# Ordering of the tensor engine's accesses to the shared `misc` PSUM bank in a hand-synchronised DLRM/CIN tower kernel

A Trainium2 kernel in raw Bass, reviewed for correctness before it was run.

## The reference

~~~python
import numpy as np
import jax
import jax.numpy as jnp
def _softmax(x, axis=-1):
    return jax.nn.softmax(x, axis=axis)
def _gelu(x):
    return jax.nn.gelu(x, approximate=True)
def _silu(x):
    return jax.nn.silu(x)
def _sigmoid(x):
    return jax.nn.sigmoid(x)
def _layernorm(x, axis=-1, eps=1e-05):
    m = jnp.mean(x, axis=axis, keepdims=True)
    v = jnp.var(x, axis=axis, keepdims=True)
    return (x - m) / jnp.sqrt(v + eps)
def _scatter_add(tgt, idx, src, axis=0):
    return tgt.at[idx].add(src)
def _segment_sum(src, seg, n):
    return jax.ops.segment_sum(src, seg, n)
kernel_name = 'mk_dlrm_tower_d1_rec_r8_ad249d'
def setup_inputs(seed: int=0):
    np.random.seed(seed)
    _w = jnp.asarray
    def _rec_inputs():
        import jax
        import jax.numpy as jnp
        _tk = jax.random.key(seed)
        dense_ctx = jax.random.normal(jax.random.fold_in(_tk, 190), (512, 16), jnp.float32)
        ids = jnp.stack([jax.random.randint(jax.random.fold_in(_tk, 200 + f), (512,), 0, v, jnp.int32) for f, v in enumerate([1000, 1250, 1250, 1250, 12500, 12500, 125000, 1000, 1000, 12500, 125000, 1000, 1250, 12500, 1000, 12500, 1000, 12500, 12500, 1000, 125000, 1000, 12500, 125000, 1000, 125000, 12500, 125000, 125000, 1250, 125000, 1000, 1000, 1000, 12500, 12500, 125000, 125000, 12500])], axis=1)
        tbl_0 = 0.05 * jax.random.normal(jax.random.fold_in(_tk, 500 + 0), (1000, 16), jnp.float32)
        tbl_1 = 0.05 * jax.random.normal(jax.random.fold_in(_tk, 500 + 1), (1250, 16), jnp.float32)
        tbl_2 = 0.05 * jax.random.normal(jax.random.fold_in(_tk, 500 + 2), (1250, 16), jnp.float32)
        tbl_3 = 0.05 * jax.random.normal(jax.random.fold_in(_tk, 500 + 3), (1250, 16), jnp.float32)
        tbl_4 = 0.05 * jax.random.normal(jax.random.fold_in(_tk, 500 + 4), (12500, 16), jnp.float32)
        tbl_5 = 0.05 * jax.random.normal(jax.random.fold_in(_tk, 500 + 5), (12500, 16), jnp.float32)
        tbl_6 = 0.05 * jax.random.normal(jax.random.fold_in(_tk, 500 + 6), (125000, 16), jnp.float32)
        tbl_7 = 0.05 * jax.random.normal(jax.random.fold_in(_tk, 500 + 7), (1000, 16), jnp.float32)
        tbl_8 = 0.05 * jax.random.normal(jax.random.fold_in(_tk, 500 + 8), (1000, 16), jnp.float32)
        tbl_9 = 0.05 * jax.random.normal(jax.random.fold_in(_tk, 500 + 9), (12500, 16), jnp.float32)
        tbl_10 = 0.05 * jax.random.normal(jax.random.fold_in(_tk, 500 + 10), (125000, 16), jnp.float32)
        tbl_11 = 0.05 * jax.random.normal(jax.random.fold_in(_tk, 500 + 11), (1000, 16), jnp.float32)
        tbl_12 = 0.05 * jax.random.normal(jax.random.fold_in(_tk, 500 + 12), (1250, 16), jnp.float32)
        tbl_13 = 0.05 * jax.random.normal(jax.random.fold_in(_tk, 500 + 13), (12500, 16), jnp.float32)
        tbl_14 = 0.05 * jax.random.normal(jax.random.fold_in(_tk, 500 + 14), (1000, 16), jnp.float32)
        tbl_15 = 0.05 * jax.random.normal(jax.random.fold_in(_tk, 500 + 15), (12500, 16), jnp.float32)
        tbl_16 = 0.05 * jax.random.normal(jax.random.fold_in(_tk, 500 + 16), (1000, 16), jnp.float32)
        tbl_17 = 0.05 * jax.random.normal(jax.random.fold_in(_tk, 500 + 17), (12500, 16), jnp.float32)
        tbl_18 = 0.05 * jax.random.normal(jax.random.fold_in(_tk, 500 + 18), (12500, 16), jnp.float32)
        tbl_19 = 0.05 * jax.random.normal(jax.random.fold_in(_tk, 500 + 19), (1000, 16), jnp.float32)
        tbl_20 = 0.05 * jax.random.normal(jax.random.fold_in(_tk, 500 + 20), (125000, 16), jnp.float32)
        tbl_21 = 0.05 * jax.random.normal(jax.random.fold_in(_tk, 500 + 21), (1000, 16), jnp.float32)
        tbl_22 = 0.05 * jax.random.normal(jax.random.fold_in(_tk, 500 + 22), (12500, 16), jnp.float32)
        tbl_23 = 0.05 * jax.random.normal(jax.random.fold_in(_tk, 500 + 23), (125000, 16), jnp.float32)
        tbl_24 = 0.05 * jax.random.normal(jax.random.fold_in(_tk, 500 + 24), (1000, 16), jnp.float32)
        tbl_25 = 0.05 * jax.random.normal(jax.random.fold_in(_tk, 500 + 25), (125000, 16), jnp.float32)
        tbl_26 = 0.05 * jax.random.normal(jax.random.fold_in(_tk, 500 + 26), (12500, 16), jnp.float32)
        tbl_27 = 0.05 * jax.random.normal(jax.random.fold_in(_tk, 500 + 27), (125000, 16), jnp.float32)
        tbl_28 = 0.05 * jax.random.normal(jax.random.fold_in(_tk, 500 + 28), (125000, 16), jnp.float32)
        tbl_29 = 0.05 * jax.random.normal(jax.random.fold_in(_tk, 500 + 29), (1250, 16), jnp.float32)
        tbl_30 = 0.05 * jax.random.normal(jax.random.fold_in(_tk, 500 + 30), (125000, 16), jnp.float32)
        tbl_31 = 0.05 * jax.random.normal(jax.random.fold_in(_tk, 500 + 31), (1000, 16), jnp.float32)
        tbl_32 = 0.05 * jax.random.normal(jax.random.fold_in(_tk, 500 + 32), (1000, 16), jnp.float32)
        tbl_33 = 0.05 * jax.random.normal(jax.random.fold_in(_tk, 500 + 33), (1000, 16), jnp.float32)
        tbl_34 = 0.05 * jax.random.normal(jax.random.fold_in(_tk, 500 + 34), (12500, 16), jnp.float32)
        tbl_35 = 0.05 * jax.random.normal(jax.random.fold_in(_tk, 500 + 35), (12500, 16), jnp.float32)
        tbl_36 = 0.05 * jax.random.normal(jax.random.fold_in(_tk, 500 + 36), (125000, 16), jnp.float32)
        tbl_37 = 0.05 * jax.random.normal(jax.random.fold_in(_tk, 500 + 37), (125000, 16), jnp.float32)
        tbl_38 = 0.05 * jax.random.normal(jax.random.fold_in(_tk, 500 + 38), (12500, 16), jnp.float32)
        _rk = jax.random.fold_in(_tk, 7)
        W_top1 = 0.05 * jax.random.normal(jax.random.fold_in(_tk, 801), (400, 512), jnp.float32)
        W_top2 = 0.0441942 * jax.random.normal(jax.random.fold_in(_tk, 802), (512, 256), jnp.float32)
        W_top3 = 0.0625 * jax.random.normal(jax.random.fold_in(_tk, 803), (256, 1), jnp.float32)
        b_top1 = jnp.zeros((512,), jnp.float32)
        b_top2 = jnp.zeros((256,), jnp.float32)
        return (dense_ctx, ids, tbl_0, tbl_1, tbl_2, tbl_3, tbl_4, tbl_5, tbl_6, tbl_7, tbl_8, tbl_9, tbl_10, tbl_11, tbl_12, tbl_13, tbl_14, tbl_15, tbl_16, tbl_17, tbl_18, tbl_19, tbl_20, tbl_21, tbl_22, tbl_23, tbl_24, tbl_25, tbl_26, tbl_27, tbl_28, tbl_29, tbl_30, tbl_31, tbl_32, tbl_33, tbl_34, tbl_35, tbl_36, tbl_37, tbl_38, W_top1, b_top1, W_top2, b_top2, W_top3)
    dense_ctx, ids, tbl_0, tbl_1, tbl_2, tbl_3, tbl_4, tbl_5, tbl_6, tbl_7, tbl_8, tbl_9, tbl_10, tbl_11, tbl_12, tbl_13, tbl_14, tbl_15, tbl_16, tbl_17, tbl_18, tbl_19, tbl_20, tbl_21, tbl_22, tbl_23, tbl_24, tbl_25, tbl_26, tbl_27, tbl_28, tbl_29, tbl_30, tbl_31, tbl_32, tbl_33, tbl_34, tbl_35, tbl_36, tbl_37, tbl_38, W_top1, b_top1, W_top2, b_top2, W_top3 = _rec_inputs()
    def _L0_rec_setup():
        import jax, jax.numpy as jnp
        import numpy as np
        B, F0, D = (256, 39, 16)
        CROSS = [128, 128, 128]
        key = jax.random.key(seed)
        k0, k1, k2, k3 = jax.random.split(key, 4)
        inputs = jax.random.normal(k0, (B, F0, D), dtype=jnp.float32)
        f0 = jax.random.normal(k1, (F0 * F0, CROSS[0]), dtype=jnp.float32) * 0.05
        f1 = jax.random.normal(k2, (CROSS[0] * F0, CROSS[1]), dtype=jnp.float32) * 0.05
        f2 = jax.random.normal(k3, (CROSS[1] * F0, CROSS[2]), dtype=jnp.float32) * 0.05
        return {'inputs': inputs, 'f0': f0, 'f1': f1, 'f2': f2}
    _L0_rec_all = _L0_rec_setup()
    _L0_rec_in = {k: v for k, v in _L0_rec_all.items() if k in ('f0', 'f1', 'f2')}
    del _L0_rec_all
    return {'dense_ctx': dense_ctx, 'ids': ids, 'tbl_0': tbl_0, 'tbl_1': tbl_1, 'tbl_2': tbl_2, 'tbl_3': tbl_3, 'tbl_4': tbl_4, 'tbl_5': tbl_5, 'tbl_6': tbl_6, 'tbl_7': tbl_7, 'tbl_8': tbl_8, 'tbl_9': tbl_9, 'tbl_10': tbl_10, 'tbl_11': tbl_11, 'tbl_12': tbl_12, 'tbl_13': tbl_13, 'tbl_14': tbl_14, 'tbl_15': tbl_15, 'tbl_16': tbl_16, 'tbl_17': tbl_17, 'tbl_18': tbl_18, 'tbl_19': tbl_19, 'tbl_20': tbl_20, 'tbl_21': tbl_21, 'tbl_22': tbl_22, 'tbl_23': tbl_23, 'tbl_24': tbl_24, 'tbl_25': tbl_25, 'tbl_26': tbl_26, 'tbl_27': tbl_27, 'tbl_28': tbl_28, 'tbl_29': tbl_29, 'tbl_30': tbl_30, 'tbl_31': tbl_31, 'tbl_32': tbl_32, 'tbl_33': tbl_33, 'tbl_34': tbl_34, 'tbl_35': tbl_35, 'tbl_36': tbl_36, 'tbl_37': tbl_37, 'tbl_38': tbl_38, 'W_top1': W_top1, 'b_top1': b_top1, 'W_top2': W_top2, 'b_top2': b_top2, 'W_top3': W_top3, 'L0_rec_f0': _L0_rec_in['f0'], 'L0_rec_f1': _L0_rec_in['f1'], 'L0_rec_f2': _L0_rec_in['f2']}
def reference(dense_ctx, ids, tbl_0, tbl_1, tbl_2, tbl_3, tbl_4, tbl_5, tbl_6, tbl_7, tbl_8, tbl_9, tbl_10, tbl_11, tbl_12, tbl_13, tbl_14, tbl_15, tbl_16, tbl_17, tbl_18, tbl_19, tbl_20, tbl_21, tbl_22, tbl_23, tbl_24, tbl_25, tbl_26, tbl_27, tbl_28, tbl_29, tbl_30, tbl_31, tbl_32, tbl_33, tbl_34, tbl_35, tbl_36, tbl_37, tbl_38, W_top1, b_top1, W_top2, b_top2, W_top3, L0_rec_f0, L0_rec_f1, L0_rec_f2):
    import jax
    import jax.numpy as jnp
    def _L0_rec_ref(inputs, f0, f1, f2):
        import jax, jax.numpy as jnp
        import numpy as np
        B, F0, D = (256, 39, 16)
        CROSS = [128, 128, 128]
        filters = [f0, f1, f2]
        x0 = inputs
        xk = inputs
        outs = []
        for W in filters:
            b, f, d = x0.shape
            g = xk.shape[1]
            z = jnp.einsum('bfd,bgd->bfgd', x0, xk).reshape(b, f * g, d)
            cur = jnp.einsum('bpd,pm->bmd', z, W)
            outs.append(cur)
            xk = cur
        result = jnp.concatenate(outs, axis=1)
        return jnp.sum(result, axis=-1)
    e = jnp.stack([tbl_0[ids[:, 0]], tbl_1[ids[:, 1]], tbl_2[ids[:, 2]], tbl_3[ids[:, 3]], tbl_4[ids[:, 4]], tbl_5[ids[:, 5]], tbl_6[ids[:, 6]], tbl_7[ids[:, 7]], tbl_8[ids[:, 8]], tbl_9[ids[:, 9]], tbl_10[ids[:, 10]], tbl_11[ids[:, 11]], tbl_12[ids[:, 12]], tbl_13[ids[:, 13]], tbl_14[ids[:, 14]], tbl_15[ids[:, 15]], tbl_16[ids[:, 16]], tbl_17[ids[:, 17]], tbl_18[ids[:, 18]], tbl_19[ids[:, 19]], tbl_20[ids[:, 20]], tbl_21[ids[:, 21]], tbl_22[ids[:, 22]], tbl_23[ids[:, 23]], tbl_24[ids[:, 24]], tbl_25[ids[:, 25]], tbl_26[ids[:, 26]], tbl_27[ids[:, 27]], tbl_28[ids[:, 28]], tbl_29[ids[:, 29]], tbl_30[ids[:, 30]], tbl_31[ids[:, 31]], tbl_32[ids[:, 32]], tbl_33[ids[:, 33]], tbl_34[ids[:, 34]], tbl_35[ids[:, 35]], tbl_36[ids[:, 36]], tbl_37[ids[:, 37]], tbl_38[ids[:, 38]]], axis=1)
    z = _L0_rec_ref(e, L0_rec_f0, L0_rec_f1, L0_rec_f2)
    z = z.reshape(z.shape[0], -1)
    h = jnp.concatenate([z, dense_ctx], axis=1)
    h = jnp.maximum(h @ W_top1 + b_top1, 0.0)
    h = jnp.maximum(h @ W_top2 + b_top2, 0.0)
    y = h @ W_top3
    return y
_drawn_inputs = setup_inputs
def setup_inputs(seed=0):
    import zlib
    import numpy as np
    out = dict(_drawn_inputs(seed))
    spreads = {'b_top1': (0.0, 0.586), 'b_top2': (0.0, 0.1)}
    factors = {'tbl_0': 4.465,
     'tbl_1': 5.157,
     'tbl_2': 4.69,
     'tbl_3': 4.831,
     'tbl_4': 4.785,
     'tbl_5': 4.99,
     'tbl_6': 4.453,
     'tbl_7': 4.655,
     'tbl_8': 5.021,
     'tbl_9': 4.594,
     'tbl_10': 4.89,
     'tbl_11': 4.736,
     'tbl_12': 4.361,
     'tbl_13': 4.266,
     'tbl_14': 4.722,
     'tbl_15': 4.883,
     'tbl_16': 5.204,
     'tbl_17': 4.89,
     'tbl_18': 5.016,
     'tbl_19': 4.581,
     'tbl_20': 5.102,
     'tbl_21': 4.823,
     'tbl_22': 4.381,
     'tbl_23': 5.137,
     'tbl_24': 4.33,
     'tbl_25': 4.488,
     'tbl_26': 4.835,
     'tbl_27': 4.767,
     'tbl_28': 4.489,
     'tbl_29': 4.806,
     'tbl_30': 5.005,
     'tbl_31': 4.52,
     'tbl_32': 4.811,
     'tbl_33': 4.824,
     'tbl_34': 4.534,
     'tbl_35': 4.757,
     'tbl_36': 4.97,
     'tbl_37': 4.886,
     'tbl_38': 5.263,
     'L0_rec_f1': 5.247,
     'L0_rec_f2': 8.0}
    for name, (base, spread) in spreads.items():
        noise = np.random.default_rng([zlib.crc32(name.encode()), seed]).standard_normal(out[name].shape)
        drawn = base * np.exp(spread * noise) if base else spread * noise
        out[name] = jnp.asarray(drawn.astype(out[name].dtype))
    for name, factor in factors.items():
        out[name] = (out[name] * factor).astype(out[name].dtype)
    return out
~~~

## The kernel before

This version failed with a data race:

~~~text
PsumBankConflict: PSUM bank conflict (core 0): PE WRITE(misc) and the earlier Activation READ(misc) both use PSUM bank 7, partitions 0-31, and nothing orders them: the earlier instruction is Activation instruction #49 and engine PE is only synchronized with Activation instructions through #48. Two engines may not access one 2048-byte PSUM bank within the same 32-partition quadrant at the same time, reads included and whether or not their bytes overlap (here partitions 0-127 on Activation and 0-127 on PE): the bank is one single-ported RAM per partition and the hardware does not arbitrate. On trn2 the NEFF runs to completion and NRT reports TRAINIUM_NC_ERROR_TYPE_PSUM_COLLISION (NRT_EXEC_COMPLETED_WITH_ERR, code 1004), a colliding read can return corrupted data and a colliding Activation or DVE write is mostly dropped; measured for every pairing of a PE write, an Activation read or write and a DVE read or write in one block, clean across quadrants and across banks. Order the two with a semaphore wait, or put them on different banks. (neuron-cc's scheduler fences such pairs, in a pass concourse does not run; Tile serializes the accesses to each PSUM bank.)
Prior Instruction I-5886 : ACT TensorCopy wait:S[g_ready]>=1 out=[dt.float32@g_sum_set:[[5120, 128], [128, 40], [1, 8]]] in=[dt.float32@misc_set:[[512, 128], [1, 40], [40, 8]]]  update:S[g_kept]++1
[cut]
~~~

~~~python
from contextlib import ExitStack
import concourse.bass as bass
import numpy as np
from concourse import mybir
F32 = mybir.dt.float32
F32R = mybir.dt.float32r
I32 = mybir.dt.int32
ALU = mybir.AluOpType
ACT = mybir.ActivationFunctionType
AX_X = mybir.AxisListType.X
P = 128
BATCH = 512
FIELDS = 39
D = 16
MAPS = 128
CB = 32
CHUNKS = BATCH // CB
N = CB * D
SHIFTS = (FIELDS + 1) // 2
PER_TILE = 3
T0 = -(-SHIFTS // PER_TILE)
SB = 8
SUBS = CB // SB
FG = FIELDS + 1
H1, H2 = 512, 256
QUARTERS = BATCH // P
PER_QUARTER = CHUNKS // QUARTERS
AT_ONCE = P // CB
GATHERS = -(-FIELDS // AT_ONCE)
E_SLOTS = 4
AHEAD = 3 * GATHERS
GATHERS_IN_SUB = [3, 3, 3, 1]
PIECES = [[0], [1]] + [[c, c + 1] for c in range(2, CHUNKS, 2)]
PIECE_OF = {c: i for i, piece in enumerate(PIECES) for c in piece}
X_SLOTS = 4
PER_STRIP = 4
STRIPS = -(-FIELDS // PER_STRIP)
SLOTS = SUBS * STRIPS
Y_BANKS = 5
BY_ACT = (0, 3, 5, 8)
BY_DVE = tuple(g for g in range(STRIPS) if g not in BY_ACT)
PRODUCTS = 3
def strip_fields(g):
    return range(PER_STRIP * g, min(PER_STRIP * g + PER_STRIP, FIELDS))
SCALED = sum(len(strip_fields(g)) for g in BY_DVE)
FILL_AT = [2, 6]
KEEP_FILL_AT = [3, 7]
DENSE_AT = 2
KEEP_DENSE_AT = 4
PRODUCT0_AT = [8, 11, 14, 17, 20, 23, 26]
LAYER0_AT = [14, 17, 20, 23, 26, 29, 31]
X1_HIGH_AT = 31
X1_LOW_AT = 32
SUM_X1_AT = 34
TURN_X0_AT = 24
KEEP_X0_T_AT = 26
SUMS_AT = [19, 29, 39, SLOTS + 9]
KEEP_SUMS_AT = [at + 1 for at in SUMS_AT]
DIAGONAL_AT = [5, 13, 22, 35]
LAYER2_AT = 13
KEEP_OUT1_AT = 12
KEEP_OUT2_AT = 18
def fills(piece):
    return len(PIECES[piece])
def fills_before(piece):
    return sum(fills(i) for i in range(piece))
def tile_shifts(t):
    return range(PER_TILE * t, min(PER_TILE * t + PER_TILE, SHIFTS))
def tile_rows(t):
    return FIELDS * len(tile_shifts(t))
def build_program(nc, a):
    with ExitStack() as ctx:
        def sb(name, shape, dt=F32):
            return ctx.enter_context(nc.sbuf_tensor(name, shape, dt))
        def bank(name, shape, dt=F32):
            return ctx.enter_context(nc.psum_tensor(name, shape, dt))
        def sem(name):
            return ctx.enter_context(nc.semaphore(name))
        ident = sb("ident", [P, P])
        mask = sb("mask", [P, SB])
        w0 = sb("w0", [PER_TILE * FIELDS, T0, MAPS])
        w1_hi = sb("w1_hi", [P, FIELDS, MAPS], F32R)
        w1_lo = sb("w1_lo", [P, FIELDS, MAPS], F32R)
        w2 = sb("w2", [P, FIELDS, MAPS])
        ids = sb("ids_sb", [P, CHUNKS, GATHERS], I32)
        first_row = sb("first_row_sb", [P, GATHERS], I32)
        rows = sb("rows", [P, CHUNKS, GATHERS], I32)
        found = sb("found", [P, E_SLOTS, GATHERS, D])
        emb = sb("emb", [2 * CB, 2, 2 * FIELDS, D])
        x0 = sb("x0", [2 * FIELDS, X_SLOTS * SUBS, D, SB])
        x0_thrice = sb("x0_thrice", [PER_TILE * FIELDS, 2, N])
        shifted = sb("shifted", [P, T0, N])
        z0 = sb("z0", [PER_TILE * FIELDS, 2, N])
        x1_hi = sb("x1_hi", [MAPS, 2, N], F32R)
        x1_lo = sb("x1_lo", [MAPS, 2, N], F32R)
        x0_t = sb("x0_t", [P, 2, SUBS, FIELDS])
        x0_diag = sb("x0_diag", [P, SUBS, SB, FG])
        first = sb("first", [P, 2, PER_STRIP, MAPS])
        scaled = sb("scaled", [P, 2, PER_STRIP, MAPS])
        added = sb("added", [P, 2, PER_STRIP, MAPS])
        product = sb("product", [P, PRODUCTS, PER_STRIP, MAPS])
        x2_t = sb("x2_t", [P, SUBS, MAPS])
        g_sum = sb("g_sum", [MAPS, FG, P])
        out0 = sb("out0", [MAPS, BATCH])
        out1 = sb("out1", [MAPS, BATCH])
        out2 = sb("out2", [MAPS, BATCH])
        dense = sb("dense_sb", [P, QUARTERS, D])
        dense_t = sb("dense_t", [D, BATCH])
        bias1 = sb("bias1", [P, H1 // P])
        bias2 = sb("bias2", [P, H2 // P])
        wt1 = sb("wt1", [P, 3, H1])
        wt1_dense = sb("wt1_dense", [D, H1])
        wt2 = sb("wt2", [P, H1 // P, H2])
        wt3 = sb("wt3", [P, H2 // P])
        w1_raw = g_sum[:, 0:FIELDS, :]
        w0_mirror = added[0:PER_TILE * FIELDS, :, :, :].rearrange("p u j m -> p (u j) m")[:, 0:T0, :]
        h1 = shifted[:, 0:H1 // P, :]
        h2 = product[:, 0:H2 // P, :, :].rearrange("p k j m -> p k (j m)")
        y = first[0:1, 0, :, :].rearrange("p j m -> p (j m)")
        strip = bank("strip", [P, Y_BANKS, PER_STRIP, MAPS])
        acc0 = bank("acc0", [MAPS, N])
        turned = bank("turned", [P, N])
        misc = bank("misc", [P, N])
        sums = misc[:, 0:SB * FG]
        x0_t_bank = misc[:, SB * FG:SB * FG + SUBS * FIELDS].rearrange("p (s f) -> p s f", s=SUBS)
        acc2 = turned[:, 0:P]
        strip_flat = strip[:, :, :, :].rearrange("p y j m -> p y (j m)")
        h1_bank = [acc0[:], strip_flat[:, 0, :], strip_flat[:, 1, :], strip_flat[:, 2, :]]
        h2_bank = [strip_flat[:, 3, :], strip_flat[:, 4, :]]
        y_bank = misc[0:1, :]
        ids_in = sem("ids_in")
        ident_in = sem("ident_in")
        mask_in = sem("mask_in")
        w0_in = sem("w0_in")
        w1_in = sem("w1_in")
        w2_in = sem("w2_in")
        dense_in = sem("dense_in")
        wt1_in = sem("wt1_in")
        wt2_in = sem("wt2_in")
        small_in = sem("small_in")
        rows_ready = sem("rows_ready")
        gathered = [sem(f"gathered_{e}") for e in range(E_SLOTS)]
        laid = [sem(f"laid_{e}") for e in range(E_SLOTS)]
        x0_filled = sem("x0_filled")
        x0_kept = sem("x0_kept")
        thrice_in = [sem(f"thrice_in_{k}") for k in range(2)]
        shifted_in = [sem(f"shifted_in_{t}") for t in range(T0)]
        w0_ready = sem("w0_ready")
        w1_hi_ready = sem("w1_hi_ready")
        w1_lo_ready = sem("w1_lo_ready")
        mask_set = sem("mask_set")
        dense_turned = sem("dense_turned")
        dense_kept = sem("dense_kept")
        z0_ready = sem("z0_ready")
        l0_step = sem("l0_step")
        x1_hi_ready = sem("x1_hi_ready")
        x1_lo_ready = sem("x1_lo_ready")
        out0_ready = sem("out0_ready")
        x0_t_turned = sem("x0_t_turned")
        x0_t_ready = sem("x0_t_ready")
        strip_ready = sem("strip_ready")
        scale_step = sem("scale_step")
        product_step = sem("product_step")
        add_step = sem("add_step")
        sum_step = sem("sum_step")
        x2_t_ready = sem("x2_t_ready")
        diag_ready = sem("diag_ready")
        g_ready = sem("g_ready")
        g_kept = sem("g_kept")
        out1_ready = sem("out1_ready")
        out2_done = sem("out2_done")
        out2_ready = sem("out2_ready")
        h1_done = sem("h1_done")
        h1_ready = sem("h1_ready")
        h2_done = sem("h2_done")
        h2_ready = sem("h2_ready")
        y_done = sem("y_done")
        y_ready = sem("y_ready")
        y_out = sem("y_out")
        def at_least(eng, s, value):
            if value > 0:
                eng.wait_ge(s, value)
        def scaled_before(u, g):
            return SCALED * u + sum(len(strip_fields(k)) for k in BY_DVE if k < g)
        def products_before(u, g):
            return len(BY_ACT) * u + sum(k < g for k in BY_ACT)
        def columns_of(c):
            return slice(c % X_SLOTS * SUBS, c % X_SLOTS * SUBS + SUBS)
        def fills_piece(c):
            if c == 0:
                return 1
            return PIECE_OF[c + 1] if c % 2 and c + 1 < CHUNKS else None
        def closes_quarter(c):
            return c and c % PER_QUARTER == 0
        ADDS = len(BY_ACT) - 2
        ADDS_A_SUB = ADDS + 1
        GATHERED = 16 * GATHERS
        LAID = 16 * AT_ONCE * 2
        block = ctx.enter_context(nc.Block())
        @block.sync
        def _(sp):
            def lay(c):
                piece = PIECE_OF[c]
                first_of = CB * PIECES[piece].index(c)
                sp.wait_ge(gathered[c % E_SLOTS], GATHERED * (c // E_SLOTS + 1))
                at_least(sp, x0_filled, fills_before(piece - 1) if piece > 1 else 0)
                for j in range(AT_ONCE):
                    count = len(range(j, FIELDS, AT_ONCE))
                    for twice in range(2):
                        begin = FIELDS * twice + j
                        sp.dma_start(
                            emb[first_of:first_of + CB, piece % 2, begin:FIELDS * (twice + 1):AT_ONCE, :],
                            found[CB * j:CB * j + CB, c % E_SLOTS, 0:count, :]).then_inc(laid[c % E_SLOTS], 16)
            def shift(c):
                sp.wait_ge(x0_kept, fills_before(PIECE_OF[c] + 1))
                at_least(sp, z0_ready, T0 * (c - 1))
                for k in range(PER_TILE):
                    sp.dma_start(x0_thrice[FIELDS * k:FIELDS * k + FIELDS, c % 2, :],
                                 x0[0:FIELDS, columns_of(c), :, :].rearrange("r s d b -> r (s d b)")
                                 ).then_inc(thrice_in[c % 2], 16)
                for t in range(T0):
                    at_least(sp, z0_ready, T0 * (c - 1) + t + 1 if c else 0)
                    for k, s in enumerate(tile_shifts(t)):
                        sp.dma_start(shifted[FIELDS * k:FIELDS * k + FIELDS, t, :],
                                     x0[s:s + FIELDS, columns_of(c), :, :].rearrange("r s d b -> r (s d b)")
                                     ).then_inc(shifted_in[t], 16)
            sp.dma_start(ids[:], a["ids"]).then_inc(ids_in, 16)
            sp.dma_start(first_row[:], a["first_row"]).then_inc(ids_in, 16)
            sp.dma_start(ident[:], a["ident"]).then_inc(ident_in, 16)
            sp.dma_start(mask[:], a["mask"]).then_inc(mask_in, 16)
            lay(0)
            shift(0)
            lay(1)
            lay(2)
            for c in range(CHUNKS):
                if c + 1 < CHUNKS:
                    shift(c + 1)
                if c + 3 < CHUNKS:
                    lay(c + 3)
            sp.wait_ge(y_ready, 1)
            sp.dma_start(a["out"].rearrange("b o -> o b"), y).then_inc(y_out, 16)
            sp.wait_ge(y_out, 16)
        @block.gpsimd
        def _(pool):
            def gather(n):
                c, k = n // GATHERS, n % GATHERS
                if k == 0 and c >= E_SLOTS:
                    pool.wait_ge(laid[c % E_SLOTS], LAID * (c // E_SLOTS))
                pool.indirect_dma_start(
                    out=found[:, c % E_SLOTS, k, :], out_offset=None, in_=a["tables"][:, :],
                    in_offset=bass.IndirectOffsetOnAxis(ap=rows[:, c, k:k + 1], axis=0),
                ).then_inc(gathered[c % E_SLOTS], 16)
            def add_product(u, k):
                pool.wait_ge(product_step, len(BY_ACT) * u + k + 3)
                if k:
                    pool.wait_ge(add_step, ADDS_A_SUB * u + k)
                pool.tensor_tensor(added[:, u % 2, :, :], added[:, u % 2, :, :],
                                   product[:, (ADDS * u + k) % PRODUCTS, :, :], ALU.add).then_inc(add_step, 1)
            def add_scaled(u):
                pool.wait_ge(add_step, ADDS_A_SUB * u + ADDS)
                pool.wait_ge(scale_step, SCALED * (u + 1))
                pool.tensor_tensor(added[:, u % 2, :, :], added[:, u % 2, :, :], scaled[:, u % 2, :, :],
                                   ALU.add).then_inc(add_step, 1)
                pool.wait_ge(add_step, ADDS_A_SUB * (u + 1))
                pool.tensor_tensor(added[:, u % 2, 0:2, :], added[:, u % 2, 0:2, :], added[:, u % 2, 2:4, :],
                                   ALU.add).then_inc(sum_step, 1)
                pool.wait_ge(sum_step, u + 1)
                at_least(pool, g_ready, u - SUBS + 1)
                pool.tensor_tensor(x2_t[:, u % SUBS, :], added[:, u % 2, 0, :], added[:, u % 2, 1, :],
                                   ALU.add).then_inc(x2_t_ready, 1)
            pool.wait_ge(ids_in, 32)
            pool.tensor_tensor(rows[:], ids[:], first_row[:].rearrange("p (o k) -> p o k", o=1)
                               .to_broadcast([P, CHUNKS, GATHERS]), ALU.add).then_inc(rows_ready, 1)
            pool.wait_ge(rows_ready, 1)
            for n in range(AHEAD):
                gather(n)
            next_one = AHEAD
            for c in range(CHUNKS):
                for s in range(SUBS):
                    u = c * SUBS + s
                    left = min(GATHERS_IN_SUB[s], CHUNKS * GATHERS - next_one)
                    for k in range(ADDS):
                        add_product(u, k)
                        if left:
                            gather(next_one)
                            next_one, left = next_one + 1, left - 1
                    add_scaled(u)
                    for _ in range(left):
                        gather(next_one)
                        next_one += 1
            assert next_one == CHUNKS * GATHERS
        @block.vector
        def _(dve):
            def products0(c, t):
                rows_of = tile_rows(t)
                if t == 0:
                    dve.wait_ge(thrice_in[c % 2], 16 * PER_TILE * (c // 2 + 1))
                dve.wait_ge(shifted_in[t], 16 * len(tile_shifts(t)) * (c + 1))
                at_least(dve, l0_step, T0 * c + t - 1)
                dve.tensor_tensor(z0[0:rows_of, (T0 * c + t) % 2, :], shifted[0:rows_of, t, :],
                                  x0_thrice[0:rows_of, c % 2, :], ALU.mult).then_inc(z0_ready, 1)
            def low_x1(c):
                at_least(dve, strip_ready, SLOTS * (c - 1))
                dve.wait_ge(x1_hi_ready, c + 1)
                dve.tensor_tensor(x1_lo[:, c % 2, :], acc0[:], x1_hi[:, c % 2, :].bitcast(F32),
                                  ALU.subtract).then_inc(x1_lo_ready, 1)
            def sum_x1(c):
                dve.tensor_reduce(out0[:, c * CB:c * CB + CB].rearrange("m (s b) -> m s b", s=SUBS),
                                  acc0[:].rearrange("m (s d b) -> m s b d", s=SUBS, d=D),
                                  AX_X, ALU.add).then_inc(out0_ready, 1)
            def diagonal(c, s):
                if s == 0:
                    dve.wait_ge(x0_t_ready, c + 1)
                at_least(dve, g_ready, SUBS * (c - 1) + s + 1)
                dve.tensor_tensor(
                    x0_diag[:, s, :, 0:FIELDS], x0_t[:, c % 2, s:s + 1, :].to_broadcast([P, SB, FIELDS]),
                    mask[:].rearrange("p (b o) -> p b o", o=1).to_broadcast([P, SB, FIELDS]),
                    ALU.mult).then_inc(diag_ready, 1)
            def scale(c, s, g):
                u = SUBS * c + s
                q = SLOTS * c + STRIPS * s + g
                if g == BY_DVE[0]:
                    if s == 0:
                        dve.wait_ge(x0_t_ready, c + 1)
                    at_least(dve, x2_t_ready, u - 1)
                    dve.wait_ge(product_step, len(BY_ACT) * u + 1)
                dve.wait_ge(strip_ready, q + 1)
                for j, f in enumerate(strip_fields(g)):
                    into = scaled[:, u % 2, j, :]
                    if g == BY_DVE[0]:
                        onto = first[:, u % 2, j, :]
                    else:
                        onto = into
                        dve.wait_ge(scale_step, scaled_before(u, g) + j - PER_STRIP + 1)
                    dve.scalar_tensor_tensor(into, strip[:, q % Y_BANKS, j, :], x0_t[:, c % 2, s, f:f + 1], onto,
                                             ALU.mult, ALU.add).then_inc(scale_step, 1)
            dve.wait_ge(mask_in, 16)
            dve.tensor_copy(x0_diag[:, :, :, FIELDS], mask[:].rearrange("p (o b) -> p o b", o=1)
                            .to_broadcast([P, SUBS, SB])).then_inc(mask_set, 1)
            dve.wait_ge(w0_in, 32)
            dve.tensor_tensor(w0[:], w0[:], w0_mirror, ALU.add).then_inc(w0_ready, 1)
            dve.wait_ge(w1_hi_ready, 1)
            dve.tensor_tensor(w1_lo[:], w1_raw, w1_hi[:].bitcast(F32), ALU.subtract).then_inc(w1_lo_ready, 1)
            for t in range(T0):
                products0(0, t)
            low_x1(0)
            sum_x1(0)
            for c in range(CHUNKS):
                for n in range(SLOTS):
                    s, g = n // STRIPS, n % STRIPS
                    if c + 1 < CHUNKS:
                        if n in PRODUCT0_AT:
                            products0(c + 1, PRODUCT0_AT.index(n))
                        if n == X1_LOW_AT:
                            low_x1(c + 1)
                        if n == SUM_X1_AT:
                            sum_x1(c + 1)
                    if n in DIAGONAL_AT:
                        diagonal(c, DIAGONAL_AT.index(n))
                    if g in BY_DVE:
                        scale(c, s, g)
        @block.scalar
        def _(act):
            def keep_x0(piece, h):
                chunks = PIECES[piece]
                if chunks[0] >= X_SLOTS:
                    act.wait_ge(x0_t_turned, chunks[-1] - X_SLOTS + 1)
                    act.wait_ge(z0_ready, T0 * (chunks[-1] - X_SLOTS + 1))
                act.wait_ge(x0_filled, fills_before(piece) + h + 1)
                dims = slice(D // len(chunks) * h, D // len(chunks) * (h + 1))
                subs = slice(columns_of(chunks[0]).start, columns_of(chunks[-1]).stop)
                act.copy(x0[:, subs, dims, :],
                         turned[0:2 * FIELDS, :].rearrange("r (d s b) -> r s d b", s=SUBS * len(chunks), b=SB)
                         ).then_inc(x0_kept, 1)
            def high_x1(c):
                at_least(act, strip_ready, SLOTS * (c - 1))
                act.wait_ge(l0_step, T0 * c + T0)
                act.copy(x1_hi[:, c % 2, :], acc0[:]).then_inc(x1_hi_ready, 1)
            def keep_x0_t(c):
                at_least(act, scale_step, SCALED * SUBS * (c - 1))
                at_least(act, diag_ready, SUBS * (c - 1))
                act.wait_ge(x0_t_turned, c + 1)
                act.copy(x0_t[:, c % 2, :, :], x0_t_bank).then_inc(x0_t_ready, 1)
            def keep_g(c, s):
                act.wait_ge(g_ready, SUBS * c + s + 1)
                at = c % PER_QUARTER * CB + s * SB
                act.copy(g_sum[:, :, at:at + SB], sums.rearrange("g (b f) -> g f b", b=SB)).then_inc(g_kept, 1)
            def keep_out1(quarter):
                act.wait_ge(g_kept, SUBS * PER_QUARTER * (quarter + 1))
                act.copy(out1[:, P * quarter:P * quarter + P], g_sum[:, FIELDS, :]).then_inc(out1_ready, 1)
            def keep_out2(quarter):
                act.wait_ge(out2_done, quarter + 1)
                act.copy(out2[:, P * quarter:P * quarter + P], acc2).then_inc(out2_ready, 1)
            def scale(c, s, g):
                u = SUBS * c + s
                q = SLOTS * c + STRIPS * s + g
                k = BY_ACT.index(g)
                if k == 0:
                    if s == 0:
                        act.wait_ge(x0_t_ready, c + 1)
                    at_least(act, scale_step, SCALED * (u - 2) + PER_STRIP if u >= 2 else 0)
                    into = first[:, u % 2, :, :]
                elif k == 1:
                    at_least(act, x2_t_ready, u - 1)
                    into = added[:, u % 2, :, :]
                else:
                    m = ADDS * u + k - 2
                    before = m - PRODUCTS
                    if before >= 0:
                        act.wait_ge(add_step, ADDS_A_SUB * (before // ADDS) + before % ADDS + 1)
                    into = product[:, m % PRODUCTS, :, :]
                act.wait_ge(strip_ready, q + 1)
                for j, f in enumerate(strip_fields(g)):
                    last = act.activation(into[:, j, :], strip[:, q % Y_BANKS, j, :], ACT.Copy,
                                          scale=x0_t[:, c % 2, s, f:f + 1])
                last.then_inc(product_step, 1)
            act.dma_start(w0[:], a["w0_upper"]).then_inc(w0_in, 16)
            act.dma_start(w0_mirror, a["w0_lower"]).then_inc(w0_in, 16)
            act.dma_start(w1_raw, a["L0_rec_f1"]).then_inc(w1_in, 16)
            act.dma_start(dense[:], a["dense_ctx"].rearrange("(t p) d -> p t d", p=P)).then_inc(dense_in, 16)
            act.dma_start(wt1[:], a["W_top1"][0:3 * MAPS, :].rearrange("(k p) n -> p k n", p=P)).then_inc(wt1_in, 16)
            act.dma_start(wt1_dense[:], a["W_top1"][3 * MAPS:3 * MAPS + D, :]).then_inc(wt1_in, 16)
            act.dma_start(wt2[:], a["W_top2"].rearrange("(k p) n -> p k n", p=P)).then_inc(wt2_in, 16)
            with nc.allow_non_contiguous_dma(reason="a few hundred words"):
                act.dma_start(bias1[:], a["b_top1"].rearrange("(k p) -> p k", p=P)).then_inc(small_in, 16)
                act.dma_start(bias2[:], a["b_top2"].rearrange("(k p) -> p k", p=P)).then_inc(small_in, 16)
                act.dma_start(wt3[:], a["W_top3"].rearrange("(k p) o -> p (k o)", p=P)).then_inc(small_in, 16)
            act.wait_ge(w1_in, 16)
            act.copy(w1_hi[:], w1_raw).then_inc(w1_hi_ready, 1)
            act.dma_start(w2[:], a["L0_rec_f2"]).then_inc(w2_in, 16)
            keep_x0(0, 0)
            keep_x0_t(0)
            high_x1(0)
            act.wait_ge(w1_lo_ready, 1)
            for c in range(CHUNKS):
                for n in range(SLOTS):
                    s, g = n // STRIPS, n % STRIPS
                    piece = fills_piece(c)
                    if piece is not None and n in KEEP_FILL_AT[0:fills(piece)]:
                        keep_x0(piece, KEEP_FILL_AT.index(n))
                    if c == 2 and n == KEEP_DENSE_AT:
                        act.wait_ge(dense_turned, 1)
                        act.copy(dense_t[:], turned[0:D, :]).then_inc(dense_kept, 1)
                    if c + 1 < CHUNKS:
                        if n == X1_HIGH_AT:
                            high_x1(c + 1)
                        if n == KEEP_X0_T_AT:
                            keep_x0_t(c + 1)
                    if n in KEEP_SUMS_AT:
                        keep_g(c, KEEP_SUMS_AT.index(n))
                    if c and n + SLOTS in KEEP_SUMS_AT:
                        keep_g(c - 1, KEEP_SUMS_AT.index(n + SLOTS))
                    if closes_quarter(c) and n == KEEP_OUT1_AT:
                        keep_out1(c // PER_QUARTER - 1)
                    if closes_quarter(c) and n == KEEP_OUT2_AT:
                        keep_out2(c // PER_QUARTER - 1)
                    if g in BY_ACT:
                        scale(c, s, g)
            keep_g(CHUNKS - 1, SUBS - 1)
            keep_out1(QUARTERS - 1)
            keep_out2(QUARTERS - 1)
            act.wait_ge(small_in, 48)
            for m in range(H1 // P):
                act.wait_ge(h1_done, m + 1)
                act.activation(h1[:, m, :], h1_bank[m], ACT.Relu, bias=bias1[:, m:m + 1]).then_inc(h1_ready, 1)
            for m in range(H2 // P):
                act.wait_ge(h2_done, m + 1)
                act.activation(h2[:, m, :], h2_bank[m], ACT.Relu, bias=bias2[:, m:m + 1]).then_inc(h2_ready, 1)
            act.wait_ge(y_done, 1)
            act.copy(y, y_bank).then_inc(y_ready, 1)
        @block.tensor
        def _(pe):
            def fill_x0(piece, h):
                chunks = PIECES[piece]
                width, count = CB * len(chunks), D // len(chunks)
                if h == 0:
                    for c in chunks:
                        pe.wait_ge(laid[c % E_SLOTS], LAID * (c // E_SLOTS + 1))
                at_least(pe, x0_kept, fills_before(piece) + h)
                if chunks[0] == PER_QUARTER:
                    pe.wait_ge(dense_kept, 1)
                at_least(pe, out2_ready, (chunks[0] - 2) // PER_QUARTER if h == 0 else 0)
                for k in range(count):
                    d = count * h + k
                    last = pe.matmul(turned[0:2 * FIELDS, width * k:width * k + width],
                                     emb[0:width, piece % 2, :, d], ident[0:width, 0:width], start=True, stop=True)
                last.then_inc(x0_filled, 1)
            def layer0(c, t):
                pe.wait_ge(z0_ready, T0 * c + t + 1)
                if t == 0:
                    at_least(pe, out0_ready, c)
                rows_of = tile_rows(t)
                pe.matmul(acc0[:], w0[0:rows_of, t, :], z0[0:rows_of, (T0 * c + t) % 2, :],
                          start=(t == 0), stop=(t == T0 - 1)).then_inc(l0_step, 1)
            def turn_x0(c):
                pe.wait_ge(x0_kept, fills_before(PIECE_OF[c] + 1))
                at_least(pe, x0_t_ready, c)
                for s in range(SUBS):
                    last = pe.matmul(x0_t_bank[:, s, :],
                                     x0[0:FIELDS, columns_of(c).start + s, :, :].rearrange("r d b -> r (d b)"),
                                     ident[0:FIELDS, 0:FIELDS], start=True, stop=True)
                last.then_inc(x0_t_turned, 1)
            def drained(q):
                u, k = q // STRIPS, q % STRIPS
                if k in BY_ACT:
                    pe.wait_ge(product_step, products_before(u, k) + 1)
                else:
                    pe.wait_ge(scale_step, scaled_before(u, k + 1))
            def layer1(c, s, g):
                q = SLOTS * c + STRIPS * s + g
                if q >= Y_BANKS:
                    drained(q - Y_BANKS)
                first_strip = s == 0 and g == 0
                if first_strip:
                    pe.wait_ge(x1_hi_ready, c + 1)
                columns = slice(P * s, P * s + P)
                fields = strip_fields(g)
                of = slice(fields[0], fields[-1] + 1)
                into = strip[:, q % Y_BANKS, 0:len(fields), :].rearrange("p j m -> p (j m)")
                hi = w1_hi[:, of, :].rearrange("p f m -> p (f m)")
                lo = w1_lo[:, of, :].rearrange("p f m -> p (f m)")
                pe.matmul(into, x1_hi[:, c % 2, columns], hi, start=True, stop=False)
                pe.matmul(into, x1_hi[:, c % 2, columns], lo, start=False, stop=False)
                if first_strip:
                    pe.wait_ge(x1_lo_ready, c + 1)
                pe.matmul(into, x1_lo[:, c % 2, columns], hi, start=False, stop=True).then_inc(strip_ready, 1)
            def sum_products(c, s):
                pe.wait_ge(x2_t_ready, SUBS * c + s + 1)
                pe.wait_ge(diag_ready, SUBS * c + s + 1)
                at_least(pe, g_kept, SUBS * c + s)
                pe.matmul(sums, x2_t[:, s, :], x0_diag[:, s, :, :].rearrange("p b f -> p (b f)"),
                          start=True, stop=True).then_inc(g_ready, 1)
            def layer2(quarter):
                pe.wait_ge(w2_in, 16)
                pe.wait_ge(g_kept, SUBS * PER_QUARTER * (quarter + 1))
                for f in range(FIELDS):
                    last = pe.matmul(acc2, w2[:, f, :], g_sum[:, f, :], start=(f == 0), stop=(f == FIELDS - 1))
                last.then_inc(out2_done, 1)
            pe.wait_ge(ident_in, 16)
            fill_x0(0, 0)
            turn_x0(0)
            pe.wait_ge(w0_ready, 1)
            for t in range(T0):
                layer0(0, t)
            pe.wait_ge(w1_hi_ready, 1)
            pe.wait_ge(w1_lo_ready, 1)
            pe.wait_ge(mask_set, 1)
            for c in range(CHUNKS):
                for n in range(SLOTS):
                    s, g = n // STRIPS, n % STRIPS
                    piece = fills_piece(c)
                    if piece is not None and n in FILL_AT[0:fills(piece)]:
                        fill_x0(piece, FILL_AT.index(n))
                    if c == 2 and n == DENSE_AT:
                        pe.wait_ge(dense_in, 16)
                        pe.wait_ge(x0_kept, fills_before(PIECE_OF[2] + 1))
                        for t in range(QUARTERS):
                            last = pe.transpose(turned[0:D, P * t:P * t + P], dense[:, t, :], ident[:])
                        last.then_inc(dense_turned, 1)
                    if c + 1 < CHUNKS:
                        if n in LAYER0_AT:
                            layer0(c + 1, LAYER0_AT.index(n))
                        if n == TURN_X0_AT:
                            turn_x0(c + 1)
                    if n in SUMS_AT:
                        sum_products(c, SUMS_AT.index(n))
                    if c and n + SLOTS in SUMS_AT:
                        sum_products(c - 1, SUMS_AT.index(n + SLOTS))
                    if closes_quarter(c) and n == LAYER2_AT:
                        pe.wait_ge(x0_kept, fills_before(PIECE_OF[c] + 1))
                        layer2(c // PER_QUARTER - 1)
                    layer1(c, s, g)
            last_strip = SLOTS * CHUNKS - 1
            pe.wait_ge(wt1_in, 32)
            pe.wait_ge(out0_ready, CHUNKS)
            pe.wait_ge(dense_kept, 1)
            for m in range(H1 // P):
                if m:
                    drained(last_strip - Y_BANKS + m)
                pe.matmul(h1_bank[m], wt1[:, 0, P * m:P * m + P], out0[:], start=True, stop=False)
                pe.matmul(h1_bank[m], wt1_dense[:, P * m:P * m + P], dense_t[:], start=False, stop=False)
            sum_products(CHUNKS - 1, SUBS - 1)
            layer2(QUARTERS - 1)
            pe.wait_ge(out1_ready, QUARTERS)
            for m in range(H1 // P):
                pe.matmul(h1_bank[m], wt1[:, 1, P * m:P * m + P], out1[:], start=False, stop=False)
            pe.wait_ge(out2_ready, QUARTERS)
            for m in range(H1 // P):
                pe.matmul(h1_bank[m], wt1[:, 2, P * m:P * m + P], out2[:], start=False, stop=True).then_inc(h1_done, 1)
            pe.wait_ge(wt2_in, 16)
            drained(last_strip - 1)
            drained(last_strip)
            for k in range(H1 // P):
                pe.wait_ge(h1_ready, k + 1)
                for m in range(H2 // P):
                    mm = pe.matmul(h2_bank[m], wt2[:, k, P * m:P * m + P], h1[:, k, :],
                                   start=(k == 0), stop=(k == H1 // P - 1))
                    if k == H1 // P - 1:
                        mm.then_inc(h2_done, 1)
            pe.wait_ge(small_in, 48)
            for k in range(H2 // P):
                pe.wait_ge(h2_ready, k + 1)
                last = pe.matmul(y_bank, wt3[:, k:k + 1], h2[:, k, :], start=(k == 0), stop=(k == H2 // P - 1))
            last.then_inc(y_done, 1)
def shift_rows():
    upper = np.full((PER_TILE * FIELDS, T0), -1)
    lower = np.full((PER_TILE * FIELDS, T0), -1)
    for s in range(SHIFTS):
        for g in range(FIELDS):
            row, t, h = FIELDS * (s % PER_TILE) + g, s // PER_TILE, (g + s) % FIELDS
            upper[row, t] = g * FIELDS + h
            if s:
                lower[row, t] = h * FIELDS + g
    return upper, lower
def by_gathers(of_fields):
    laid = np.zeros((len(of_fields), GATHERS * AT_ONCE), np.int32)
    laid[:, 0:FIELDS] = of_fields
    return laid.reshape(len(of_fields), GATHERS, AT_ONCE).transpose(0, 2, 1)
def kernel(**inputs):
    import concourse.bacc as bacc
    from concourse.bass_utils import run_bass_kernel_spmd
    arrays = {name: np.ascontiguousarray(value) for name, value in inputs.items()}
    arrays["ident"] = np.eye(P, dtype=np.float32)
    arrays["mask"] = np.tile(np.eye(SB, dtype=np.float32), (P // SB, 1))
    tables = [arrays.pop(f"tbl_{f}") for f in range(FIELDS)]
    starts = np.cumsum([0] + [len(table) for table in tables[:-1]])
    arrays["tables"] = np.concatenate(tables)
    arrays["first_row"] = np.ascontiguousarray(np.repeat(by_gathers(starts[None])[0], CB, axis=0))
    arrays["ids"] = np.ascontiguousarray(
        by_gathers(arrays["ids"]).reshape(CHUNKS, CB, AT_ONCE, GATHERS).transpose(2, 1, 0, 3)
        .reshape(P, CHUNKS, GATHERS))
    w0_rows = arrays.pop("L0_rec_f0")
    for name, rows in zip(("w0_upper", "w0_lower"), shift_rows()):
        laid = np.zeros((*rows.shape, MAPS), w0_rows.dtype)
        laid[rows >= 0] = w0_rows[rows[rows >= 0]]
        arrays[name] = laid
    for name in ("L0_rec_f1", "L0_rec_f2"):
        arrays[name] = np.ascontiguousarray(arrays[name].reshape(FIELDS, MAPS, MAPS).transpose(1, 0, 2))
    nc = bacc.Bacc("TRN2", target_bir_lowering=False, num_devices=1)
    a = {name: nc.dram_tensor(f"in_{name}", value.shape, mybir.dt.from_np(value.dtype), kind="ExternalInput").ap()
         for name, value in arrays.items()}
    a["out"] = nc.dram_tensor("out_y", (BATCH, 1), F32, kind="ExternalOutput").ap()
    build_program(nc, a)
    result = run_bass_kernel_spmd(nc, [{f"in_{name}": value for name, value in arrays.items()}], core_ids=[0])
    return result.results[0]["out_y"]
~~~

## The change

In the chunk loop the PSUM bank `misc` holds two things: `sums`, the per-sub-chunk field sums, and `x0_t_bank`, the transposed embeddings of the next chunk. The change makes the two uses take turns. `turn_x0` now waits until the scalar engine has copied out the first `sums` of the current chunk (`g_kept`), and the second `sum_products` of a chunk waits until the transposed embeddings have been copied out (`x0_t_ready`). Every tensor-engine write to the bank then follows the scalar engine's last read of it.

~~~diff
--- before.py
+++ after.py
@@ -494,8 +494,9 @@
                           start=(t == 0), stop=(t == T0 - 1)).then_inc(l0_step, 1)
             def turn_x0(c):
                 pe.wait_ge(x0_kept, fills_before(PIECE_OF[c] + 1))
                 at_least(pe, x0_t_ready, c)
+                at_least(pe, g_kept, SUBS * (c - 1) + 1)
                 for s in range(SUBS):
                     last = pe.matmul(x0_t_bank[:, s, :],
                                      x0[0:FIELDS, columns_of(c).start + s, :, :].rearrange("r d b -> r (d b)"),
                                      ident[0:FIELDS, 0:FIELDS], start=True, stop=True)
@@ -527,8 +528,10 @@
             def sum_products(c, s):
                 pe.wait_ge(x2_t_ready, SUBS * c + s + 1)
                 pe.wait_ge(diag_ready, SUBS * c + s + 1)
                 at_least(pe, g_kept, SUBS * c + s)
+                if s == 1 and c + 1 < CHUNKS:
+                    pe.wait_ge(x0_t_ready, c + 2)
                 pe.matmul(sums, x2_t[:, s, :], x0_diag[:, s, :, :].rearrange("p b f -> p (b f)"),
                           start=True, stop=True).then_inc(g_ready, 1)
             def layer2(quarter):
                 pe.wait_ge(w2_in, 16)
~~~

## The check

The check is the build for the chip, then a run in the instruction-level simulator with its race detector on. The run must end, and the outputs must be finite and agree with the reference within bounds. The ways it can end:

A. it passes
B. a data race: two accesses to the same memory (SBUF, PSUM or DRAM) that nothing orders, a PSUM bank conflict among them
C. a semaphore race: a wait that different increments can meet, or an increment or clear that is not ordered with a wait and can change what the wait sees
D. deadlock or hang: instructions wait on each other for ever, whether the build finds the cycle, the simulator stops, or the run times out
E. NaN or inf turns up in an output or on the way
F. wrong values: finite, but they differ from the reference by more than the check allows
G. a read of memory that was never written or still holds another tile's data, or an access out of bounds
H. the build refuses the kernel: no space, an operand or instruction that the hardware rules do not allow, or a check of the builder such as low-precision accumulation
I. the chip stops the program with an error

## The review, before the run

**`misc` bank, steady state.** PE writes it and ACT reads it. Here `SLOTS` = 4·10 = 40, `SUMS_AT` = [19, 29, 39, 49] and `KEEP_SUMS_AT` = [20, 30, 40, 50]. In trip c the chain is:
- `sum_products(c,0)` at PE slot 19, then `keep_g(c,0)` at ACT slot 20.
- `turn_x0(c+1)` at PE slot 24, now waiting for `g_kept` ≥ 4c+1.
- `keep_x0_t(c+1)` at ACT slot 26.
- `sum_products(c,1)` at PE slot 29, now waiting for `x0_t_ready` ≥ c+2.

Later sums wait on `at_least(pe, g_kept, SUBS * c + s)`. For `turn_x0(0)` the bound is −3 and is skipped. `sum_products(0,0)` follows `keep_x0_t(0)` through `diag_ready`. The reported conflict is closed.

**New waits as cycles.** ACT reaches slot 20 needing only PE slots ≤ 19. It reaches slot 26 needing strips ≤ 25 and PE's slot 24. Neither wait closes a loop inside a trip. For c = 15 the second wait is guarded by `c + 1 < CHUNKS`, and `turn_x0` is not called.

**`turned` bank.** Fills wait on `x0_kept`. The fill after the dense transposes waits on `dense_kept`. `layer2` waits on `x0_kept`. Fills after it wait on `out2_ready` ≥ 1, 1, 2, 2, 3 for pieces starting at 6, 8, 10, 12, 14. Safe.

**`acc0`.** ACT reads first, then DVE after `x1_hi_ready`, then PE after `out0_ready` ≥ c. Safe.

**`strip` banks.** `drained(q - Y_BANKS)` names the one engine that reads each strip. The tail uses strips 635–639 for banks 0–4, which matches `h1_bank` and `h2_bank`. Safe.

**SBUF rings.** The ring waits of `found`, `emb`, `x0`, `shifted`, `z0`, `x1_hi`/`x1_lo`, `x0_t`, `first`, `scaled`, `added`, `product` and `x2_t` each cover the last reader. The aliases `w1_raw` and `w0_mirror` are released by `w1_lo_ready` and, through PE, by `w0_ready`. `g_sum` reuse in a new quarter is ordered after `layer2`'s reads because `sum_products(4q,0)` follows `layer2` on PE. Safe.

**Semaphores.** Each compute semaphore has one incrementing engine. Shared DMA semaphores are waited on at their full totals. Safe.

**Shapes and numerics.** In `misc`, `sums` and `x0_t_bank` use 320 + 156 = 476 of 512 words. The change adds waits only and alters no arithmetic.

**`g_kept` counts over the last trip: least trust.** ACT calls `keep_g(c, …)` inside trip c only for slots 20 and 30. Entry 40 equals `SLOTS`, so it is never an `n` of its own trip. It is served by `if c and n + SLOTS in KEEP_SUMS_AT`, at slot 0 of trip c+1. Entry 50 is served at slot 10 of trip c+1.

For c = 15 there is no next trip, so both `keep_g(15,2)` and `keep_g(15,3)` must come from the tail. The ACT tail holds only `keep_g(CHUNKS - 1, SUBS - 1)`, which is `keep_g(15,3)`. No line calls `keep_g(15,2)`. On PE, 39 is still inside the trip, so `sum_products(15,2)` does run in the loop and one tail call is right there. The two engines' schedules differ by one at this boundary.

The counts are as follows:
- Chunks 0–14 give 60 increments of `g_kept`, and `keep_g(15,0)` and `keep_g(15,1)` make 62.
- PE's tail `sum_products(15,3)` needs `g_kept` ≥ 4·15+3 = 63 before it can raise `g_ready` from 63 to 64.
- ACT's tail `keep_g(15,3)` needs `g_ready` ≥ 64 before it can raise `g_kept` to 63.

Each waits for the other for ever. SP then also waits for `y_ready` without end. Even past that point, `keep_out1(3)` and `layer2(3)` need `g_kept` ≥ 64, and only 63 increments exist.

The earlier version stopped on its race in the first chunk, so it never reached this tail. No unordered access was found between that point and the tail, so the hang should be the first failure.

A 2%, B 4%, C 1%, D 90%, E 0.5%, F 1%, G 0.5%, H 0.5%, I 0.5%

Forecast: D.

## The result

The version deadlocked.

~~~text
DeadlockException: Deadlock detected!
simulate(): machine quiescent with 12 timeline(s) still parked — deadlock:
  core 0 I-11241: parked on DeviceAcquire { device: Engine { engine: PE, component: WAIT_STAGE }, role: OTHER, parts: DeviceParts { mask: 65535, mode: 0 } }
  core 0 I-11241: parked on SemWait { wait: SyncWait { sync_type: semaphore, id: 151, ant_name: Some("g_kept"), wait_mode: sem_ge_imm, wait_value: Some(63), wait_reg: None }, receive_overhead_ns: 29 }
  core 0 I-11243: parked on DeviceAcquire { device: Engine { engine: PE, component: WAIT_STAGE }, role: OTHER, parts: DeviceParts { mask: 65535, mode: 0 } }
  core 0 I-11323: parked on SemWait { wait: SyncWait { sync_type: semaphore, id: 97, ant_name: Some("barrier_Pool_Activation_PE_DVE_SP_release"), wait_mode: sem_ge_imm, wait_value: Some(1), wait_reg: None }, receive_overhead_ns: 11 }
  core 0 I-11327: parked on SemWait { wait: SyncWait { sync_type: semaphore, id: 96, ant_name: Some("barrier_Pool_Activation_PE_DVE_SP_gather"), wait_mode: sem_ge_imm, wait_value: Some(4), wait_reg: None }, receive_overhead_ns: 8 }
  core 0 I-718: parked on SemWait { wait: SyncWait { sync_type: semaphore, id: 160, ant_name: Some("y_ready"), wait_mode: sem_ge_imm, wait_value: Some(1), wait_reg: None }, receive_overhead_ns: 0 }
  core 0 I-7681: parked on SemWait { wait: SyncWait { sync_type: semaphore, id: 150, ant_name: Some("g_ready"), wait_mode: sem_ge_imm, wait_value: Some(64), wait_reg: None }, receive_overhead_ns: 8 }
  core 0 I-7683: parked on DeviceAcquire { device: Engine { engine: Activation, component: WAIT_STAGE }, role: OTHER, parts: DeviceParts { mask: 65535, mode: 0 } }
  core 0 I-7685: parked on DeviceAcquire { device: Engine { engine: Activation, component: WAIT_STAGE }, role: OTHER, parts: DeviceParts { mask: 65535, mode: 0 } }
  core 0 I-7687: parked on DeviceAcquire { device: Engine { engine: Activation, component: WAIT_STAGE }, role: OTHER, parts: DeviceParts { mask: 65535, mode: 0 } }
  Core 0: ACT waits for PE, PE waits for ACT.
  Core 0: ACT is stuck at I-7681 (TensorCopy, kernel.py:387): g_ready (Sem150) is 63 and must be >= 64. PE I-11241 (Matmult, kernel.py:534) would add 1, but PE is stuck at it.
  Core 0: PE is stuck at I-11241 (Matmult, kernel.py:534): g_kept (Sem151) is 62 and must be >= 63. ACT I-7681 (TensorCopy, kernel.py:387) would add 1, but ACT is stuck at it.
[cut]
~~~

## The repair

A later version passed the same check. Against the failing version:

~~~diff
--- before.py
+++ after.py
@@ -456,7 +456,9 @@
                         keep_out2(c // PER_QUARTER - 1)
                     if g in BY_ACT:
                         scale(c, s, g)
-            keep_g(CHUNKS - 1, SUBS - 1)
+            for s, at in enumerate(KEEP_SUMS_AT):
+                if at >= SLOTS:
+                    keep_g(CHUNKS - 1, s)
             keep_out1(QUARTERS - 1)
             keep_out2(QUARTERS - 1)
             act.wait_ge(small_in, 48)
~~~

## Why

**The slot numbers.** `SLOTS` is 4 · 10 = 40. `SUMS_AT` is [19, 29, 39, 49], and `KEEP_SUMS_AT = [at + 1 for at in SUMS_AT]` is [20, 30, 40, 50]. A trip runs n from 0 to 39. An entry below 40 is served in its own trip. An entry of 40 or more is served in the next trip, by the tests `n + SLOTS in SUMS_AT` on PE and `n + SLOTS in KEEP_SUMS_AT` on ACT.

The third sub-chunk is therefore inside the trip on PE (39) and outside it on ACT (40). For the last chunk there is no next trip, so the tail must finish what is left over. PE is left with one call, `sum_products(15, 3)`. ACT is left with two, `keep_g(15, 2)` and `keep_g(15, 3)`. Its tail holds only `keep_g(CHUNKS - 1, SUBS - 1)`, which is `keep_g(15, 3)`.

**The counts at the end of the loops.**
- ACT has kept chunks 0 to 14 in full, the last two pieces at slots 0 and 10 of trip 15. That is 60, and `keep_g(15, 0)` and `keep_g(15, 1)` make `g_kept` 62.
- PE has summed 60 plus the first three pieces of chunk 15, so `g_ready` is 63.

**The ring.** In PE's code the tail call `sum_products(CHUNKS - 1, SUBS - 1)` waits through `at_least(pe, g_kept, SUBS * c + s)` for 4 · 15 + 3 = 63. Its matmul, which comes after that wait, would raise `g_ready` to 64. In ACT's code the tail `keep_g(15, 3)` first waits for `g_ready` ≥ 4 · 15 + 3 + 1 = 64. Its copy, which comes after that wait, would raise `g_kept` to 63.

PE thus waits for an increment that stands behind ACT's wait, and ACT for one that stands behind PE's wait. The tool prints these numbers: "g_ready (Sem150) is 63 and must be >= 64" and "g_kept (Sem151) is 62 and must be >= 63". SP is parked on `y_ready`, which is raised only at the end of ACT's code.

**Part of the two added waits.** None. `turn_x0` is not called after chunk 15, and the wait in `sum_products` is guarded by `s == 1 and c + 1 < CHUNKS`. The wait that PE hangs on stood in the version before, as did ACT's short tail. That version stopped on a conflict whose earlier instruction waited for `g_ready` ≥ 1, which is `keep_g(0, 0)`. That it would have hung at the tail is read from the code, not run. The new waits did remove the reported conflict, since this run went on to chunk 15 and the later version, which keeps them, passed.

**The repair.** The only change is the tail loop over `KEEP_SUMS_AT` with `if at >= SLOTS:`, which calls `keep_g(15, 2)` and then `keep_g(15, 3)`. The first needs `g_ready` ≥ 63, which is already met, and raises `g_kept` to 63. PE's sum then runs, and the second call brings `g_kept` to 64, the value that `keep_out1(3)` and `layer2(3)` wait for.

This is a cure and not a silencing. The missing call also copies columns 112 to 119 of `g_sum` for the last quarter, that is batch rows 496 to 503. Lowering PE's wait instead would have let the next matmul overwrite `sums` with that copy never made, and `keep_out1(3)` and `layer2(3)` would still have waited for a `g_kept` of 64 (not run). The condition is taken from the schedule list itself, so ACT's tail follows the list if entries move across the end of the trip; PE's tail is still one fixed call and would have to be checked again (not run).

The printed message is cut, but the two lines naming ACT and PE give the whole ring.

## On a chip

A chip that reaches this tail would hang too, because by the code the increments of `g_kept` and `g_ready` still to come stand behind these two waits. The Trainium skill, "Debugging Trainium Hangs", lists unsatisfiable semaphore waits among the usual causes of kernel hangs. No chip run is shown.

## The review in hindsight

The review was right in letter and cause. The deciding step was to follow each entry of `KEEP_SUMS_AT` to the line that serves it, and to do the same for the final chunk: "Entry 40 equals `SLOTS`, so it is never an `n` of its own trip."

It then compared the two tails and saw that one leftover call is right on PE, where the entry is 39, but that ACT needs two. Its numbers, 62 against 63 for `g_kept` and 63 against 64 for `g_ready`, are the ones the tool printed.

It also did not stop at the changed lines. It closed the `misc` bank conflict first, then looked at code that the earlier run had not reached because it stopped in the first chunk. No real flaw shows in the steps that bear on the result.

## What to carry to other kernels

Where a software pipeline carries work over into the next trip, list for each engine which entries of its schedule fall at or beyond the trip length, and check that the code after the loop serves exactly those. Two engines whose schedules differ by one slot can have different leftovers, so equal-looking tails deserve a count. Compare the total increments of each semaphore with the largest value anyone waits for. When a fix gets a kernel past an early failure, also review the code that the earlier run never reached.
